# A change to a kernel

A Trainium2 kernel in raw Bass. Each change is traced through the code before it is run; then its result is given, and at the end why.

## The inputs

From the reference program:

~~~python
kernel_name = 'mk_gnn_ffn_d1_gnn_r8_c108a9'
~~~

The reference program's inputs, by name, type and shape:

~~~text
x: float32 [6250, 256]
src: int32 [206250]
dst: int32 [206250]
L0_gnn_W_heads: float32 [8, 64, 256]
L0_gnn_b_heads: float32 [8, 64]
L0_gnn_a_heads: float32 [8, 128]
L0_gnn_g_heads: float32 [8, 64]
L0_gnn_beta_heads: float32 [8, 64]
L0_gnn_W_out: float32 [256, 512]
L0_gnn_b_out: float32 [256]
L0_gnn_a_out: float32 [512]
L0_gnn_g_out: float32 [256]
L0_gnn_beta_out: float32 [256]
L0_ffn_router_w: float32 [8, 256]
L0_ffn_w1: float32 [8, 256, 256]
L0_ffn_b1: float32 [8, 256]
L0_ffn_w2: float32 [8, 256, 256]
L0_ffn_b2: float32 [8, 256]
~~~

## The kernel

This version passes the check below. Parts that the changes do not touch are left out, as marked.

~~~python
import concourse.bass as bass
from concourse import mybir
from contextlib import ExitStack
FP32 = mybir.dt.float32
BF16 = mybir.dt.bfloat16
FP16 = mybir.dt.float16
I32 = mybir.dt.int32
U16 = mybir.dt.uint16
U32 = mybir.dt.uint32
ALU = mybir.AluOpType
ACT = mybir.ActivationFunctionType
AX = mybir.AxisListType
P = 128
NODES = 6250
FEAT = 256
HEADS = 8
HDIM = 64
HD = HEADS * HDIM
# ... lines 19 to 23 left out
BLOCKS = NODES // NB
CHUNK_BLOCKS = 10
CHUNKS = BLOCKS // CHUNK_BLOCKS
assert CHUNKS * CHUNK_BLOCKS == BLOCKS and CHUNK_BLOCKS % 2 == 0 and BLOCKS % 2 == 0 and BLOCKS <= 64
EP = max(p for p in range(1, P + 1) if EDGES % p == 0)
ECOLS = EDGES // EP
EVEN = 112
assert EVEN % 16 == 0 and EVEN < min(NB, EP)
PARTS = 6
PCOLS = ECOLS // PARTS
assert PARTS * PCOLS == ECOLS
PART_TILES = (EP * PCOLS + 2 * (P - 1) * BLOCKS) // P
GROUP = 4
HALVES = 2
MOST_TILES = (EDGES + P * BLOCKS) // P
LANE_GROUPS = 2
STEPS = -(-MOST_TILES // (GROUP * LANE_GROUPS)) * GROUP * LANE_GROUPS
COLS = -(-STEPS // P) * P
GROUPS = STEPS // GROUP
LANE_RING = 2
LANE_CHUNKS = GROUPS // LANE_GROUPS
assert LANE_CHUNKS * LANE_GROUPS == GROUPS
PIECES = 3
DST_LOW = 1024
# ... lines 48 to 58 stand in the diff
assert LANE_CHUNKS % LANE_RING == 0
EXP_SET = "natural_log_exp_and_others"
ROW1 = HD + HEADS
ROW2 = FEAT + 4
class Chain:
    def __init__(self, eng, sem, base=0):
        self.eng, self.sem, self.base, self.n = eng, sem, base, 0
    def mark(self, ins):
        ins.then_inc(self.sem, 1)
        self.n += 1
    def wait(self):
        self.eng.wait_ge(self.sem, self.base + self.n)
def column(ap, width):
    return ap.unsqueeze(2).to_broadcast([ap.shape[0], ap.shape[1], width])
def middle(ap, count):
    return ap.unsqueeze(1).to_broadcast([ap.shape[0], count, ap.shape[1]])
class Beside:
# ... lines 76 to 78 left out
    def upto(self, step):
        while True:
            ready = [(d, n) for n, d in enumerate(self.due) if d is not None and (step is None or d <= step)]
# ... lines 82 to 85 left out
class Stage:
    def __init__(self, nc, ctx, sems, name):
        self.nc, self.ctx, self.sems, self.name = nc, ctx, sems, name
    def sb(self, name, shape, dt=FP32):
        return self.ctx.enter_context(self.nc.sbuf_tensor(f"{self.name}_{name}", shape, dt))
    def ps(self, name, shape, dt=FP32):
        return self.ctx.enter_context(self.nc.psum_tensor(f"{self.name}_{name}", shape, dt))
    def sem(self, name):
        return self.sems.enter_context(self.nc.semaphore(f"{self.name}_{name}"))
    def block(self):
        return self.ctx.enter_context(self.nc.Block())
def constants(nc, ctx, sems):
    st = Stage(nc, ctx, sems, "const")
    k = {
        "ident": st.sb("ident", [P, P]),
        "iota": st.sb("iota", [P, P]),
# ... lines 102 to 105 left out
    with ExitStack() as inner:
        block = inner.enter_context(nc.Block())
        @block.gpsimd
        def _(pool):
            nc.gpsimd.memset(k["ident"][:, :], 0.0).then_inc(zeroed, 1)
            nc.gpsimd.memset(k["eps"][:, :], LN_EPS)
            nc.gpsimd.iota(k["iota"][:, :], pattern=[[1, P]], base=0, channel_multiplier=0,
                           allow_small_or_imprecise_dtypes=True)
            nc.gpsimd.iota(k["iota_p"][:, :], pattern=[[0, 1]], base=0, channel_multiplier=1,
# ... lines 115 to 119 left out
def project_heads(nc, ctx, sems, k, x, w_heads, b_heads, a_heads, table1, s_src1, banks, spare):
    st = Stage(nc, ctx, sems, "proj")
# ... lines 122 to 128 left out
    w_rows = st.sb("w_rows", [P, HD // P, FEAT])
    w_t = st.sb("w_t", [P, KF, HD])
    a_cols = st.sb("a_cols", [P, HD // P, OUT])
    wa = st.sb("wa", [P, KF, OUT])
    b_col = st.sb("b_col", [P, HD // P])
    b_wide = st.sb("b_wide", [P, HD // P, P])
# ... lines 135 to 138 left out
    wide_ps, small_ps, ps_t, ps_h, ps_s = banks
# ... lines 140 to 182 left out
        dve, seq = nc.vector, Chain(nc.vector, s["vec"])
# ... lines 184 to 206 left out
    def scalar():
# ... lines 208 to 213 left out
        act.dma_start(b_row[:, 0:HD], flat_b.partition_broadcast(P)).then_inc(s["b_loaded"], 16)
# ... lines 215 to 217 left out
        for odd in range(PER_COLUMN):
            at = slice(odd * HDIM, (odd + 1) * HDIM)
            for side in range(2):
                first = side * HEADS + odd
                act.dma_start(flat_a[at, first:first + (HD // P - 1) * (OUT + PER_COLUMN) + 1:OUT + PER_COLUMN],
# ... lines 223 to 233 left out
        act.activation(b_row[:, HD:ROW1], ps_t[:, HEADS:OUT], ACT.Copy).then_inc(s["wa_kept"], 1)
# ... lines 235 to 241 left out
        for when, (what, n) in sorted(steps(), key=lambda one: one[0]):
# ... lines 243 to 258 left out
            else:
# ... lines 260 to 264 left out
                act.activation(rows[0:NB, n % ROWS, 0:HD], ps_h[0:NB, :], ACT.Copy)
                act.activation(rows[0:NB, n % ROWS, HD:ROW1], ps_s[0:NB, HEADS:OUT], ACT.Copy)
                act.activation(s_src1[0:NB, n, :], ps_s[0:NB, 0:HEADS], ACT.Copy).then_inc(s["rows_kept"], 1)
    def tensor():
# ... lines 269 to 271 left out
        for f in range(KF):
            for q in range(HD // P):
# ... lines 274 to 276 left out
        for f in range(KF):
            for q in range(HD // P):
                pe.matmul(small_ps[:, f, 0:OUT], w_rows[:, q, f * P:(f + 1) * P], a_cols[:, q, :], start=q == 0, stop=q == HD // P - 1)
        pe.wait_ge(s["b_widened"], 1)
        for q in range(HD // P):
            ins = pe.matmul(ps_t[:, 0:OUT], b_wide[:, q, :], a_cols[:, q, :], start=q == 0, stop=q == HD // P - 1)
# ... lines 283 to 289 left out
        for when, (what, n) in sorted(steps(), key=lambda one: one[0]):
# ... lines 291 to 307 left out
            else:
                for f in range(KF):
                    ins = pe.matmul(ps_s[0:NB, 0:OUT], normed_t[:, n % 2, f, :], wa[:, f, :], start=f == 0, stop=f == KF - 1)
# ... lines 311 to 319 left out
def sort_edges(nc, sems, k, src, dst, node_of, local_of, step_info, first_row, lane_rows, projection):
    with ExitStack() as ctx:
        st = Stage(nc, ctx, sems, "sort")
# ... lines 323 to 328 left out
        place = st.sb("place", [EP, PARTS, 2, PCOLS])
        flat_place = place[:, :, :, :].rearrange("p a h t -> p (a h t)")
# ... lines 331 to 336 left out
        before = st.sb("before", [P, P])
# ... lines 338 to 375 left out
        assert COLS <= 2048 and 64 * (DST_LOW - 1) < 65536
# ... lines 377 to 379 left out
        assert PCOLS % COLUMNS == 0 and COLUMNS % SLOTS == 0
# ... lines 381 to 387 left out
        packed = st.sb("packed", [P, 2, PART_TILES], FP16)
        TB = -(-PART_TILES // P)
        packed_t = st.sb("packed_t", [P, PARTS, TB, 2, P], FP16)
        reached = st.sb("reached", [P, 2, PART_TILES])
        SWEEPS = PCOLS // COLUMNS
        EVACUATED, TURNED, TURNS_OUT = 1, 2, 4
        assert TURNS_OUT < SWEEPS and TB <= 4
        step_of = st.sb("step_of", [P, PARTS * TB])
        QUARTER = COLS // 4
        def later(row, rows, dt):
            at = member_all[:, row * 2 * COLS:(row + rows) * 2 * COLS]
            return at.bitcast(dt).rearrange("p (r s) -> p r s", r=rows)
        goes_to = later(0, 2, FP32)
        route = member_all[:, 0:2 * COLS].bitcast(FP16).rearrange("p (u s) -> p u s", u=2)
# ... lines 402 to 412 stand in the diff
                 "local_made local_turned lane_kept lanes_stored")
        s = {n: st.sem(n) for n in names.split()}
        ps_a, ps_b = st.ps("ps_a", [P, 2, 512]), st.ps("ps_b", [P, 2, 512])
        ps_c, ps_d = st.ps("ps_c", [P, 2, 512]), st.ps("ps_d", [P, 2, 512])
        ps_r = [ps_b, ps_c]
        works, kept = projection(ctx, (ps_b, ps_c, ps_a[:, 1, :], ps_a[:, 0, :], ps_d[:, 1, :]),
                                 member_all[:, X_AT:X_AT + 4 * CHUNK_BLOCKS * FEAT].bitcast(FP32))
        block = st.block()
        @block.sync
        def _(sp):
            for to, edge_ends, there in ((src_i, src, s["src_loaded"]), (dst_i, dst, s["dst_loaded"])):
                by_row = edge_ends.rearrange("(p t) -> p t", p=EP)
                for at in (slice(0, EVEN), slice(EVEN, EP)):
# ... lines 426 to 430 left out
        @block.gpsimd
        def _(pool):
# ... lines 433 to 444 left out
            nc.gpsimd.iota(count_tiles[:, :], pattern=[[1, COLS]], base=0, channel_multiplier=0, **exact)
            nc.gpsimd.iota(count_all_h[:, :], pattern=[[1, COLS]], base=0, channel_multiplier=0, **exact)
            nc.gpsimd.iota(lanes_h[:, :], pattern=[[1, P]], base=0, channel_multiplier=0, **exact)
# ... lines 448 to 473 left out
        @block.vector
        def _(dve):
# ... lines 476 to 481 left out
            seq.mark(nc.vector.tensor_scalar(high[:, :], high[:, :], MAGIC, None, ALU.add))
            seq.wait()
            seq.mark(nc.vector.tensor_scalar(key[:, :], high[:, :], -MAGIC, None, ALU.add))
            seq.wait()
            def take_targets():
                dve.wait_ge(s["dst_loaded"], 32)
                seq.mark(nc.vector.tensor_scalar(scratch_i[:, :], dst_i[:, :], 10, None, ALU.logical_shift_right))
                nc.vector.tensor_scalar(src_i[:, :], dst_i[:, :], DST_LOW - 1, None, ALU.bitwise_and).then_inc(s["dst_used"], 1)
                dve.wait_ge(s["shaped"], 1)
                nc.vector.tensor_copy(before_b[:, :], before[0:EP, :]).then_inc(s["cast"], 1)
            def numbers():
                yield ranked_at(0, 9)
                seq.mark(nc.vector.tensor_scalar(high[:, :], high[:, :], -MAGIC, -float(NB), ALU.add, ALU.mult))
                yield ranked_at(0, 15)
                seq.wait()
                seq.mark(nc.vector.scalar_tensor_tensor(high[:, :], low[:, :], float(P), high[:, :], ALU.add, ALU.add))
                yield ranked_at(0, 23)
                seq.wait()
                seq.mark(nc.vector.scalar_tensor_tensor(high[:, :], scratch_i[:, :], float(P), high[:, :], ALU.mult, ALU.add))
# ... lines 501 to 506 left out
            for part in range(PARTS):
# ... lines 508 to 511 left out
                for b in range(BLOCKS):
                    nc.vector.tensor_scalar(member[:, b * PCOLS:(b + 1) * PCOLS], key[:, cols], float(b), None, ALU.is_equal)\
# ... lines 514 to 519 left out
                seq.mark(nc.vector.tensor_scalar(left_i[:, :], done_i[:, :], P - 1, None, ALU.bitwise_and))
# ... lines 521 to 528 left out
                seq.mark(nc.vector.scalar_tensor_tensor(count_i[:, :], upto[:, PCOLS - 1:PCOLS], float(P - 1), first_edge[:, :],
# ... lines 530 to 538 left out
                seq.mark(nc.vector.scalar_tensor_tensor(first_edge[:, :], first_tile[:, part:part + 1], float(P), first_edge[:, :],
# ... lines 540 to 543 left out
                seq.mark(nc.vector.tensor_scalar(total[:, :], upto[:, :], 1.0 / 512, MAGIC, ALU.mult, ALU.add))
                seq.wait()
                seq.mark(nc.vector.tensor_scalar(start[0:BLOCKS, :], total[0:BLOCKS, :], -MAGIC, 512.0, ALU.add, ALU.mult))
# ... lines 547 to 551 left out
                for pair in range(PAIRS):
# ... lines 553 to 556 left out
                    nc.vector.copy_predicated(place[:, part, :, :], both.bitcast(U16), ps_r[turn % RANKS][0:EP, :, 0:PCOLS])\
# ... lines 558 to 560 left out
            seq.mark(nc.vector.tensor_scalar(count_i[:, :], done[:, :], float(P - 1), None, ALU.add))
# ... lines 562 to 569 left out
            seq.mark(nc.vector.scalar_tensor_tensor(size_key[:, :], tiles_all[:, :], float(P), k["iota_p"][:, :], ALU.mult, ALU.add))
# ... lines 571 to 574 left out
            seq.mark(nc.vector.tensor_tensor(place_i[:, :].rearrange("p (a t) -> p a t", t=PCOLS), place[:, :, 0, :], place[:, :, 1, :],
# ... lines 576 to 579 left out
            seq.mark(nc.vector.tensor_scalar(scratch_i[:, :], place_i[:, :], P - 1, None, ALU.bitwise_and))
# ... lines 581 to 585 left out
            nc.vector.tensor_scalar(at_rank[:, :], k["iota"][:, 0:BLOCKS], rank_of[:, :], None, ALU.is_equal).then_inc(s["is_compared"], 1)
# ... lines 587 to 598 left out
            nc.vector.tensor_scalar(first_row[:, :], ps_a[0:1, 1, 0:BLOCKS], float(NB), None, ALU.mult)
            nc.vector.tensor_copy(tile[:, :], place_i[:, :]).then_inc(s["lane_known"], 1)
            dve.wait_ge(s["lane_known"], 2)
            def place_steps(part):
                dve.wait_ge(s["step_known"], part + 1)
                for t in range(TB):
                    n = part * TB + t
                    w = min(P, PART_TILES - t * P)
                    seq.mark(nc.vector.tensor_scalar(step_of[0:w, n:n + 1], ps_d[0:w, part % 2, t:t + 1], k["iota_p"][0:w, :],
                                                     float(t * P), ALU.add, ALU.add))
# ... lines 609 to 614 left out
                    if slot not in SCALED:
                        nc.vector.tensor_scalar(by_lane[:, slot, 0, :], lanes_h[:, :], lane[:, value_at], low[:, value_at],
                                                ALU.is_equal, ALU.mult)
                        nc.vector.tensor_scalar(by_lane[:, slot, 1, :], lanes_h[:, :], lane[:, value_at], high[:, value_at],
                                                ALU.is_equal, ALU.mult)
                    nc.vector.tensor_scalar(by_tile[:, slot, :], count_tiles_h[:, :], tile[:, value_at], None, ALU.is_equal)\
                        .then_inc(s["slot_made"], 1)
                if part:
                    place_steps(part - 1)
            place_steps(PARTS - 1)
            seq.wait()
            blocks = block_row[:, 1:STEPS + 1]
            last, here = flags[:, 0, 0:STEPS], flags[:, 1, 0:STEPS]
            def by_group(row):
# ... lines 629 to 662 stand in the diff
                seq.mark(nc.vector.tensor_tensor(place, spread, nowhere, ALU.add))
                yield
                firsts, nexts = by_group(blocks)[:, :, 0], by_group(block_row[:, 1 + GROUP:STEPS + 1])[:, :, 0]
                ended, taken_to = flags[:, 0, 0:GROUPS], flags[:, 0, GROUPS:2 * GROUPS]
                seq.mark(nc.vector.tensor_tensor(ended[:, 0:GROUPS - 1], firsts[:, 0:GROUPS - 1], nexts, ALU.not_equal))
# ... lines 668 to 677 stand in the diff
            for n in range(PARTS * TB):
                w = min(P, PART_TILES - n % TB * P)
                if n >= 2:
                    dve.wait_ge(s["route_used"], n - 1)
                nc.vector.tensor_scalar(route[0:w, n % 2, :], count_all_h[0:w, :], step_of[0:w, n:n + 1], None,
                                        ALU.is_equal).then_inc(s["route_made"], 1)
                if n >= 1:
                    next(numbers_of_banks, None)
                if n % 4 == 3:
                    next(numbers_of_banks, None)
            dve.wait_ge(s["route_used"], PARTS * TB)
            for _ in numbers_of_banks:
                pass
            for half, ps in enumerate((ps_a, ps_b)):
                seq.mark(nc.vector.tensor_scalar(final_i[:, 2 * half * QUARTER:2 * (half + 1) * QUARTER].rearrange("p (q t) -> p q t", q=2),
                                                 ps[:, :, 0:QUARTER], 16.0, k["iota_p"][:, :], ALU.mult, ALU.max))
            seq.wait()
            seq.mark(nc.vector.tensor_scalar(part_i[:, :], final_i[:, :], 17, None, ALU.logical_shift_right))
            seq.mark(nc.vector.tensor_scalar(part2_i[:, :], final_i[:, :], 10, P - 1, ALU.logical_shift_right, ALU.bitwise_and))
            seq.wait()
            seq.mark(nc.vector.tensor_scalar(count_tiles[:, :], part_i[:, :], 0.0, NO_NODE, ALU.is_equal, ALU.mult))
            seq.wait()
            nc.vector.tensor_tensor(local_of[:, :], count_tiles[:, :], part2_i[:, :], ALU.add).then_inc(s["local_made"], 1)
            seq.mark(nc.vector.tensor_scalar(final_i[:, :], final_i[:, :], DST_LOW - 1, None, ALU.bitwise_and))
            dve.wait_ge(s["local_made"], 1)
            seq.mark(nc.vector.tensor_scalar(count_tiles[:, :], part_i[:, :], -1.0, 0.0, ALU.add, ALU.max))
            seq.wait()
            seq.mark(nc.vector.scalar_tensor_tensor(node_of[:, :], count_tiles[:, :], float(DST_LOW), final_i[:, :],
                                                    ALU.mult, ALU.add))
            seq.wait()
        @block.scalar
        def _(act):
            nc.scalar.activation(block_row[:, :], k["iota"][0:1, 0:1].to_broadcast([1, STEPS + 2]), ACT.Copy, bias=-1.0)\
# ... lines 711 to 722 left out
            for q in range(4):
                of_step = (ps_c, ps_d)[q // 2][:, q % 2, 0:QUARTER]
                at, n = q * QUARTER, min(QUARTER, STEPS - q * QUARTER)
# ... lines 726 to 759 left out
            for q, ps in enumerate((ps_c[:, 0, :], ps_c[:, 1, :], ps_d[:, 0, :], ps_d[:, 1, :])):
                n = min(4, COLS // P - 4 * q)
                nc.scalar.activation(lane_t[:, 4 * q:4 * q + n, :], ps[:, 0:n * P].rearrange("p (n l) -> p n l", l=P), ACT.Copy)\
                    .then_inc(s["lane_kept"], 1)
        @block.tensor
        def _(pe):
# ... lines 766 to 822 left out
            def sweep_columns(part, first, last):
                for n in range(part * PCOLS + first * COLUMNS, part * PCOLS + last * COLUMNS):
# ... lines 825 to 828 left out
                    for number, ps in enumerate((ps_a, ps_b)):
                        ins = nc.tensor.matmul(ps[:, part % 2, 0:PART_TILES], by_lane[:, slot, number, :], by_tile[:, slot, :],
# ... lines 831 to 852 left out
            for part in range(PARTS):
                if part >= 2:
                    pe.wait_ge(s["packed_made"], part - 1)
                both_numbers = [ps[:, part % 2, 0:PART_TILES] for ps in (ps_a, ps_b)]
                for ps in both_numbers:
                    nc.tensor.matmul(ps, zeros_h[:, 0:P], zeros_h[:, :], start=True, stop=False)
# ... lines 859 to 864 left out
                for ps in both_numbers:
                    ins = nc.tensor.matmul(ps, zeros_h[:, 0:P], zeros_h[:, :], start=False, stop=True)
# ... lines 867 to 881 left out
                                          local_of[:, t * P:(t + 1) * P], k["ident"][:, :])
            ins.then_inc(s["local_turned"], 1)
def takes_by(step):
    return min(step, ALONE * GROUP) + max(0, -(-step // GROUP) - ALONE)
def done_by(rank):
    return STEPS if rank == BLOCKS - 1 else MOST_TILES * (rank + 1) // BLOCKS
AHEAD = 2
LATE = 8
ADDED_LATE = 3
LATE_OUT = LATE + 2 * GROUP
EACH_TURN = {"zeroed": 1, "split": 4, "is_split": 1, "hot_made": GROUPS, "turn_made": GROUPS, "scored": GROUPS, "reduced": GROUPS,
             "added": GROUPS, "leaky": GROUPS, "is_weight": GROUPS, "brought": GROUPS, "ready": STEPS, "summed": STEPS, "taken": takes_by(STEPS)}
def aggregate_heads(nc, sems, k, s, gathered, lanes_in, table, s_src, node_of, local_of, step_info, lane_rows, sums_of, beside):
    with ExitStack() as ctx:
# ... lines 896 to 904 stand in the diff
        hot = st.sb("hot", [P, HOTS, GROUP, P])
        hot_t = st.sb("hot_t", [P, TURNS, GROUP * P], BF16)
        lanes = st.sb("lanes", [P, LANE_RING, LANE_GROUPS * GROUP * P], BF16)
        pieces = st.sb("pieces", [P, BLOCKS, PIECES, heads], BF16)
        rest = hot[:, :, :, :].rearrange("p u j l -> p (u j l)")[:, 0:2 * BLOCKS * heads]\
            .rearrange("p (n b h) -> p n b h", b=BLOCKS, h=heads)
        score = st.sb("score", [P, 3, GROUP, heads])
# ... lines 912 to 918 stand in the diff
        EACH = PIECES * heads
        SCORES_BEHIND = 1
        emptied = st.sem("emptied")
        works = beside(ctx, s["taken"], s["is_split"])
        block = st.block()
        @block.sync
        def _(sp):
            extra = Beside(*(work() for work in works["sync"]))
            for n in range(LANE_CHUNKS):
                extra.upto((n - LANE_RING - 1) * LANE_GROUPS * GROUP)
                if n >= LANE_RING:
                    sp.wait_ge(s["turn_made"], (n - LANE_RING + 1) * LANE_GROUPS)
                first, count = n * LANE_GROUPS * GROUP, LANE_GROUPS * GROUP
# ... lines 932 to 934 left out
            extra.upto(None)
        @block.gpsimd
        def _(pool):
            for g in range(GROUPS):
                for j in range(GROUP):
                    step = g * GROUP + j
                    if g >= RING and j % 2 == 0:
                        pool.wait_ge(s["summed"], (g - RING) * GROUP + j + 2)
                    nc.gpsimd.indirect_dma_start(
                        out=rows[:, g % RING, j, :], out_offset=None, in_=table[:, :],
                        in_offset=bass.IndirectOffsetOnAxis(ap=node_of[:, step:step + 1], axis=0)).then_inc(gathered[g % RING], 16)
        def take_info(g, engine):
            _, (bank, place) = nc.values_load_multi_w_load_instructions(
# ... lines 948 to 960 stand in the diff
        def _(dve):
            seq = Chain(dve, s["split"])
            extra = Beside(*(work() for work in works["vector"]))
            def make_turn(g):
                n, part = g // LANE_GROUPS, g % LANE_GROUPS
                dve.wait_ge(lanes_in[n % LANE_RING], 16 * (n // LANE_RING + 1))
                if g >= TURNS:
                    dve.wait_ge(s["scored"], g - TURNS + 1)
                nc.vector.tensor_scalar(hot_t[:, g % TURNS, :],
                                        lanes[:, n % LANE_RING, part * GROUP * P:(part + 1) * GROUP * P],
                                        k["iota_p"][:, :], None, ALU.is_equal).then_inc(s["turn_made"], 1)
            def make_hot(g):
                if g >= HOTS:
                    dve.wait_ge(s["summed"], (g - HOTS + 1) * GROUP)
                nc.vector.tensor_tensor(hot[:, g % HOTS, :, :], middle(iota[:, :], GROUP),
                                        column(local_of[:, g * GROUP:(g + 1) * GROUP], P), ALU.is_equal)\
                    .then_inc(s["hot_made"], 1)
# ... lines 978 to 984 stand in the diff
                dve.wait_ge(s["reduced"], g + 1)
                nc.vector.tensor_tensor(score[:, g % 3, :, :], score[:, g % 3, :, :],
                                        rows[:, g % RING, :, width:width + heads], ALU.add).then_inc(s["added"], 1)
            def make_leaky(g):
                dve.wait_ge(s["added"], g + 1)
                flat = score[:, g % 3, :, :].rearrange("p j h -> p (j h)")
                nc.vector.scalar_tensor_tensor(flat, flat, SLOPE, flat, ALU.mult, ALU.max).then_inc(s["leaky"], 1)
            def weigh(g, j):
                by_head = rows[:, g % RING, j, 0:width].rearrange("p (h d) -> p h d", h=heads)
                nc.vector.tensor_tensor(by_head, by_head, column(near[:, g % 2, j, :], width // heads), ALU.mult)\
                    .then_inc(s["ready"], 1)
            nc.vector.memset(zeros[:, :], 0.0).then_inc(s["zeroed"], 1)
            nc.vector.tensor_copy(iota[:, :], k["iota"][:, :])
# ... lines 998 to 1007 left out
            for g in range(TURN_AHEAD):
                make_turn(g)
                if g < AHEAD:
                    make_hot(g)
                if 1 <= g <= AHEAD:
# ... lines 1013 to 1015 left out
            for g in range(GROUPS):
                dve.wait_ge(s["is_weight"], g + 1)
                nc.vector.tensor_copy(near[:, g % 2, :, :], weight[:, g % 3, :, :]).then_inc(s["brought"], 1)
                if g + AHEAD < GROUPS:
                    reduce_pieces(g + AHEAD)
                dve.wait_ge(s["brought"], g + 1)
                weigh(g, 0)
                if g + AHEAD < GROUPS:
                    add_target(g + AHEAD)
                extra.upto(g * GROUP)
                weigh(g, 1)
                if g + AHEAD < GROUPS:
                    make_leaky(g + AHEAD)
# ... lines 1029 to 1034 left out
                if g + AHEAD < GROUPS:
                    make_hot(g + AHEAD)
                extra.upto(g * GROUP + 3)
            extra.upto(None)
        @block.scalar
        def _(act):
# ... lines 1041 to 1044 left out
            def take(bank, place, summed, takes):
                here = banks[:, bass.ds(bank, width)]
                act.wait_ge(s["summed"], summed)
                if takes:
                    act.wait_ge(emptied, takes)
                nc.scalar.activation(sums_of[:, bass.ds(place * width, width)], here, ACT.Copy).then_inc(s["taken"], 1)
                act.wait_ge(s["taken"], takes + 1)
                nc.scalar.activation(here, k["iota"][:, 0:1].to_broadcast([P, width]), ACT.Copy, scale=0.0).then_inc(emptied, 1)
            extra = Beside(*(work() for work in works["scalar"]))
            act.preload_act_table_set(EXP_SET)
            for g in range(AHEAD):
                make_weight(g)
            for g in range(ALONE):
                info = flush_info(g, mybir.EngineType.Activation)
                for j in range(GROUP):
                    step = g * GROUP + j
                    take(info[j], info[GROUP + j], step + 1, step)
                    if j == 1:
                        make_weight(g + AHEAD)
                    extra.upto(step)
            for g in range(ALONE, GROUPS):
                if g + AHEAD < GROUPS:
                    make_weight(g + AHEAD)
                for j in range(GROUP - 1):
                    extra.upto(g * GROUP + j)
                bank, place = take_info(g, mybir.EngineType.Activation)
                take(bank, place, (g + 1) * GROUP, takes_by(g * GROUP))
                extra.upto(g * GROUP + GROUP - 1)
            extra.upto(None)
        @block.tensor
        def _(pe):
            pe.wait_ge(s["zeroed"], 1)
            for b in range(SUM_BANKS):
                for q in range(4):
                    nc.tensor.matmul(banks[:, b * 512 + q * P:b * 512 + (q + 1) * P], zeros[:, :], zeros[:, :], start=True, stop=True)
            pe.wait_ge(s["is_split"], 1)
            blocks = {}
            def source_scores(g):
                if g % IDS == 0:
                    first, count = g * GROUP, min(IDS, GROUPS - g) * GROUP
                    _, found = nc.values_load_multi_w_load_instructions(
                        step_info[0:1, first:first + count], engines=(mybir.EngineType.PE,), min_val=0, max_val=BLOCKS - 1,
# ... lines 1087 to 1098 stand in the diff
                _, found = nc.values_load_multi_w_load_instructions(
                    step_info[64:65, first:first + count], engines=(mybir.EngineType.PE,), min_val=0,
                    max_val=(SUM_BANKS - 1) * 512, skip_runtime_bounds_check_because="the sort writes them within bounds")
                return found
            extra = Beside(*(work() for work in works["tensor"]))
            for g in range(SCORE_AHEAD):
                source_scores(g)
            for g in range(GROUPS):
                info = bank_info(g * 2 * GROUP, GROUP)
                if g >= ALONE:
                    pe.wait_ge(emptied, takes_by((g if g < ALONE + BACK + 1 else g - BACK + 1) * GROUP))
# ... lines 1110 to 1117 stand in the diff
                    if j == SCORES_BEHIND and g + SCORE_AHEAD < GROUPS:
                        source_scores(g + SCORE_AHEAD)
                    extra.upto(step)
            extra.upto(None)
def aggregate_out(nc, sems, k, s, gathered, lanes_in, table, s_src, node_of, local_of, step_info, lane_rows, sums_of, beside, loads):
    with ExitStack() as ctx:
        st = Stage(nc, ctx, sems, "out")
        RING, HOTS, TURNS, BANKS = OUT_RING, 6, 10, 3
        BATCH, LEAD = 4, 6
        BATCHES = GROUPS // BATCH
        assert BATCHES * BATCH == GROUPS
        TURN_AHEAD = LEAD + BATCH
        rows = st.sb("rows", [P, RING, GROUP, ROW2])
        hot = st.sb("hot", [P, HOTS, GROUP, P])
        hot_t = st.sb("hot_t", [P, TURNS, GROUP * P], BF16)
        lanes = st.sb("lanes", [P, LANE_RING, LANE_GROUPS * GROUP * P], BF16)
        pieces = st.sb("pieces", [P, BLOCKS, PIECES], BF16)
# ... lines 1135 to 1138 left out
        banks = st.ps("banks", [P, BANKS, HALVES, FEAT])
        ps_s = st.ps("ps_s", [P, 512])
# ... lines 1141 to 1145 left out
        block = st.block()
        def block_ids(engine, first_group):
            first, count = first_group * GROUP, min(BATCH, GROUPS - first_group) * GROUP
            _, found = nc.values_load_multi_w_load_instructions(
                step_info[96:97, first:first + count], engines=(engine,), min_val=0, max_val=BLOCKS - 1,
                skip_runtime_bounds_check_because="the sort writes them within bounds")
            return [nc.s_assert_within(v, 0, BLOCKS - 1, skip_runtime_bounds_check_because="a block") for v in found]
        @block.sync
# ... lines 1154 to 1168 left out
        @block.gpsimd
        def _(pool):
            for g in range(GROUPS):
                for j in range(GROUP):
                    step = g * GROUP + j
                    if g >= RING and j % HALVES == 0:
                        pool.wait_ge(s["summed"], base["summed"] + (g - RING) * GROUP + j + HALVES)
                    nc.gpsimd.indirect_dma_start(
                        out=rows[:, g % RING, j, :], out_offset=None, in_=table[:, :],
                        in_offset=bass.IndirectOffsetOnAxis(ap=node_of[:, step:step + 1], axis=0)).then_inc(gathered[g % RING], 16)
        @block.vector
        def _(dve):
# ... lines 1181 to 1183 left out
            def make_turn(g):
                n, part = g // LANE_GROUPS, g % LANE_GROUPS
                dve.wait_ge(lanes_in[n % LANE_RING], lanes_base + 16 * (n // LANE_RING + 1))
                if g >= TURNS:
                    dve.wait_ge(s["scored"], base["scored"] + (g - TURNS) // BATCH + 1)
                nc.vector.tensor_scalar(hot_t[:, g % TURNS, :],
                                        lanes[:, n % LANE_RING, part * GROUP * P:(part + 1) * GROUP * P],
                                        k["iota_p"][:, :], None, ALU.is_equal).then_inc(s["turn_made"], 1)
            def reduce_pieces(batch):
                dve.wait_ge(s["scored"], base["scored"] + batch + 1)
                nc.vector.tensor_reduce(picked[:, batch % 2, :],
                                        ps_s[:, 0:BATCH * GROUP * PIECES].rearrange("p (j c) -> p j c", c=PIECES),
                                        AX.X, ALU.add).then_inc(s["reduced"], 1)
            def add_target(g):
                dve.wait_ge(gathered[g % RING], gathered_base[g % RING] + (g // RING + 1) * 16 * GROUP)
                dve.wait_ge(s["reduced"], base["reduced"] + g // BATCH + 1)
# ... lines 1200 to 1205 left out
            def weigh(g, j):
                step = g * GROUP + j
                nc.vector.tensor_scalar(hot[:, g % HOTS, j, :], k["iota"][:, :], local_of[:, step:step + 1],
                                        weight[:, g % 3, j:j + 1], ALU.is_equal, ALU.mult).then_inc(s["ready"], 1)
            def add_bank(run):
                for step in range(run * HALVES, (run + 1) * HALVES):
                    if step % (BATCH * GROUP) == 0:
                        places["now"] = block_ids(mybir.EngineType.DVE, step // GROUP)
                    place = places["now"][step % (BATCH * GROUP)]
                    if step % HALVES == 0:
                        dve.wait_ge(s["summed"], base["summed"] + (run + 1) * HALVES)
                    if step:
                        dve.wait_ge(s["taken"], base["taken"] + step)
                    here = sums_of[:, bass.ds(place * FEAT, FEAT)]
                    nc.vector.tensor_tensor(here, banks[:, run % BANKS, step % HALVES, :], here, ALU.add).then_inc(s["taken"], 1)
# ... lines 1221 to 1233 left out
            for g in range(AHEAD):
# ... lines 1235 to 1237 left out
            for g in range(GROUPS + 2):
                if g < GROUPS:
                    dve.wait_ge(s["is_weight"], base["is_weight"] + g + 1)
                    if g >= HOTS:
                        dve.wait_ge(s["summed"], base["summed"] + (g - HOTS + 1) * GROUP)
                    weigh(g, 0)
                if (g + AHEAD + 1) % BATCH == 0 and g + AHEAD + 1 < GROUPS:
                    reduce_pieces((g + AHEAD + 1) // BATCH)
# ... lines 1246 to 1248 left out
                if g + AHEAD < GROUPS:
                    add_target(g + AHEAD)
                if ADDED_LATE <= g * HALVES < STEPS // HALVES + ADDED_LATE:
# ... lines 1252 to 1255 left out
                if g + AHEAD < GROUPS:
                    make_leaky(g + AHEAD)
# ... lines 1258 to 1262 left out
                if ADDED_LATE <= g * HALVES + 1 < STEPS // HALVES + ADDED_LATE:
# ... lines 1264 to 1266 left out
        @block.scalar
        def _(act):
# ... lines 1269 to 1273 left out
            for g in range(AHEAD):
                make_weight(g)
            for g in range(GROUPS):
                extra.upto(g * GROUP)
                if g + AHEAD < GROUPS:
                    make_weight(g + AHEAD)
                extra.upto(g * GROUP + GROUP - 1)
            extra.upto(None)
        @block.tensor
        def _(pe):
            def source_scores(batch):
                blocks = block_ids(mybir.EngineType.PE, batch * BATCH)
                pe.wait_ge(s["turn_made"], base["turn_made"] + (batch + 1) * BATCH)
                if batch:
                    pe.wait_ge(s["reduced"], base["reduced"] + batch)
                flat = pieces[:, :, :].rearrange("p b c -> p (b c)")
                for n in range(BATCH * GROUP):
                    turn = (batch * BATCH + n // GROUP) % TURNS
                    ins = nc.tensor.matmul(ps_s[:, n * PIECES:(n + 1) * PIECES], hot_t[:, turn, n % GROUP * P:(n % GROUP + 1) * P],
                                           flat[:, bass.ds(blocks[n] * PIECES, PIECES)], start=True, stop=True)
# ... lines 1294 to 1298 left out
            for g in range(GROUPS):
                for j in range(GROUP):
                    step, run = g * GROUP + j, (g * GROUP + j) // HALVES
                    if step % HALVES == 0 and run >= BANKS:
                        pe.wait_ge(s["taken"], base["taken"] + (run - BANKS + 1) * HALVES)
                    pe.wait_ge(s["ready"], base["ready"] + step + 1)
                    nc.tensor.matmul(banks[:, run % BANKS, step % HALVES, :], hot[:, g % HOTS, j, :], rows[:, g % RING, j, 0:FEAT],
# ... lines 1306 to 1308 left out
                    extra.upto(step)
            extra.upto(None)
def project_out(nc, ctx, sems, k, taken, src_split, s_src1, sums1, g_heads, beta_heads, w_out, b_out, a_out, first_row, table2, s_src2):
    st = Stage(nc, ctx, sems, "mid")
    OUT = FEAT + 2
    RQ, KQ = FEAT // P, HD // P
    FRONT = KQ * NB
    SHARES = 4
    work = st.sb("work", [P, RQ, HD])
# ... lines 1318 to 1328 left out
    ps_t, ps_h = st.ps("ps_t", [P, 512]), st.ps("ps_h", [P, 512])
# ... lines 1330 to 1334 left out
    def sync():
# ... lines 1336 to 1349 left out
        for rank in range(BLOCKS):
            yield done_by(rank) + LATE + 32
            sp.wait_ge(s["rows_made"], rank + 1)
            _, (first,) = nc.values_load_multi_w_load_instructions(
                first_row[:, rank:rank + 1], engines=(mybir.EngineType.SP,), min_val=0, max_val=NODES - NB,
                skip_runtime_bounds_check_because="the sort writes them within bounds")
            for at in (slice(0, EVEN), slice(EVEN, NB)):
                sp.dma_start(table2[bass.ds(first + at.start, at.stop - at.start), :], rows[at, :]).then_inc(s["stored"], 16)
        yield STEPS + LATE + 44
        sp.wait_ge(s["stored"], 32 * BLOCKS)
    def vector():
        dve, seq = nc.vector, Chain(nc.vector, s["vec"])
# ... lines 1362 to 1378 left out
        for rank in range(BLOCKS):
# ... lines 1380 to 1382 left out
            for h in range(HEADS):
                seq.mark(dve.bn_stats(stats[:, h, :], sums1[0:NB, rank * HD + h * HDIM:rank * HD + (h + 1) * HDIM]))
# ... lines 1385 to 1419 left out
    def scalar():
        act, seq = nc.scalar, Chain(nc.scalar, s["act_seq"])
# ... lines 1422 to 1430 left out
        for rank in range(BLOCKS):
# ... lines 1432 to 1439 left out
            for part in range(SHARES):
# ... lines 1441 to 1444 left out
                for h in range(part * HEADS // SHARES, (part + 1) * HEADS // SHARES):
                    ins = act.activation(normed[:, h * HDIM:(h + 1) * HDIM], sums1[0:NB, rank * HD + h * HDIM:rank * HD + (h + 1) * HDIM],
# ... lines 1447 to 1505 left out
def experts(nc, ctx, sems, k, taken, loaded, weights_loaded, s_src1, sums2, x, g_out, beta_out, router_w, w1_sb, b1, w2_sb, b2, first_row, out):
    st = Stage(nc, ctx, sems, "moe")
# ... lines 1508 to 1523 left out
        st.sb(n, [NB, 1]) for n in ("root_1", "root_2", "newton", "scale_1", "scale_2", "more", "less"))
# ... lines 1525 to 1530 left out
    ps_h = st.ps("ps_h", [P, 2, 512])
    ps_y, ps_x = st.ps("ps_y", [P, 512]), st.ps("ps_x", [P, 512])
# ... lines 1533 to 1536 left out
    names = ("loaded b_loaded vec act_seq vec_body var_1 is_root_1 is_given is_power is_first var_2 is_root_2 is_base is_token turned "
             "turn_kept logits reduced is_prob combined combine_turned combine_kept router_turned router_kept hidden_made hidden_kept "
# ... lines 1539 to 1547 left out
    def first_node(rank):
        _, (node,) = nc.values_load_multi_w_load_instructions(
            first_row[:, rank:rank + 1], engines=(mybir.EngineType.SP,), min_val=0, max_val=NODES - NB,
            skip_runtime_bounds_check_because="the sort writes them within bounds")
# ... lines 1552 to 1587 left out
    def front_vector():
        dve, seq = nc.vector, Chain(nc.vector, s["vec"])
# ... lines 1590 to 1598 left out
        for rank in range(BLOCKS):
# ... lines 1600 to 1646 left out
            dve.tensor_tensor(probs[:, :, :], logits_ps, column(share[:, :], EXPERTS), ALU.subtract).then_inc(s["reduced"], 1)
# ... lines 1648 to 1668 left out
            for n in range(2):
                seq.mark(dve.tensor_tensor(pick[:, n, :, :], middle(k["iota"][0:NB, 0:EXPERTS], 2),
# ... lines 1671 to 1698 left out
    def front_scalar():
        act, seq = nc.scalar, Chain(nc.scalar, s["act_seq"])
# ... lines 1701 to 1703 left out
        for rank in range(BLOCKS):
# ... lines 1705 to 1723 left out
            act.wait_ge(s["reduced"], pair + 1)
# ... lines 1725 to 1820 left out
def build(nc, t):
    with ExitStack() as ctx, ExitStack() as sems:
# ... lines 1823 to 1825 left out
        node_of = shared.sb("node_of", [P, COLS], I32)
        local_of = shared.sb("local_of", [P, COLS])
        step_info = shared.sb("step_info", [P, GROUPS * 2 * GROUP], I32)
        first_row = shared.sb("first_row", [1, BLOCKS], I32)
        s_src2 = shared.sb("s_src2", [P, BLOCKS])
        table1 = nc.dram_tensor("table1", [NODES, ROW1], FP32, kind="Internal").ap()
        table2 = nc.dram_tensor("table2", [NODES, ROW2], FP32, kind="Internal").ap()
        lane_rows = nc.dram_tensor("lane_rows", [COLS, P], BF16, kind="Internal").ap()
        gnn = {n: t["L0_gnn_" + n] for n in ("W_heads b_heads a_heads g_heads beta_heads W_out b_out a_out g_out beta_out").split()}
        ffn = {n: t["L0_ffn_" + n] for n in "router_w w1 b1 w2 b2".split()}
        def projection(inner, banks, spare):
            return project_heads(nc, inner, sems, k, t["x"], gnn["W_heads"], gnn["b_heads"], gnn["a_heads"], table1, s_src1, banks, spare)
        sort_edges(nc, sems, k, t["src"], t["dst"], node_of, local_of, step_info, first_row, lane_rows, projection)
        agg = {n: shared.sem("agg_" + n) for n in EACH_TURN}
# ... lines 1840 to 1846 stand in the diff
            aggregate_heads(nc, sems, k, agg, gathered, lanes_in, table1, s_src1, node_of, local_of, step_info, lane_rows, sums1, project)
        late = Stage(nc, ctx, sems, "late")
        sums2 = late.sb("sums2", [P, BLOCKS * FEAT])
        w1_sb = late.sb("w1", [P, FEAT // P, EXPERTS, FEAT])
        w2_sb = late.sb("w2", [P, FEAT // P, EXPERTS, FEAT])
        loads = [(sb[:, q, :, :], w[:, q * P:(q + 1) * P, :].rearrange("e p f -> p e f"))
                 for sb, w in ((w1_sb, ffn["w1"]), (w2_sb, ffn["w2"])) for q in range(FEAT // P)]
        def mix(inner, taken, loaded, count):
            return experts(nc, inner, sems, k, taken, loaded, count, s_src1, sums2, t["x"], gnn["g_out"], gnn["beta_out"], ffn["router_w"],
                           w1_sb, ffn["b1"], w2_sb, ffn["b2"], first_row, t["out"])
        aggregate_out(nc, sems, k, agg, gathered, lanes_in, table2, s_src2, node_of, local_of, step_info, lane_rows, sums2, mix, loads)
def kernel(**inputs):
    import numpy as np
    import concourse.bacc as bacc
# ... lines 1861 to 1869 left out
~~~

## The check

Each version is built for the chip and then run in the instruction-level simulator with its race detector on. The run must end, and the outputs must be finite and agree with the reference within bounds. A version can fail by a data race, a semaphore race, a deadlock, NaN or inf, wrong values, a read of memory that it has not written, or a refusal by the build. The simulator fills memory that was never written with NaN and refuses most reads of bytes that still belong to an earlier tile.

## Change 1, to the kernel above

~~~diff
--- before.py
+++ after.py
@@ -48,11 +48,10 @@
 MAGIC = 1.5 * 2.0 ** 23
 TILE_SHIFT = P.bit_length() - 1
 assert 1 << TILE_SHIFT == P
-SUM_BANKS = 4
-assert SUM_BANKS & (SUM_BANKS - 1) == 0
-NOWHERES = 2
+SUM_BANKS = 3
+NOWHERES = 1
 ALONE = -(-3 * BLOCKS // GROUP)
-BACK = 3
+BACK = 2
 NOWHERE = 100000.0
 NO_NODE = 1000.0
 HEADS_RING, OUT_RING = 6, 9
@@ -402,11 +401,12 @@
         final_i, part_i, part2_i = (later(r, 1, I32)[:, 0, :] for r in (2, 3, 4))
         flags = later(5, 2, FP32)[0:1, :, :]
         assert GROUP % NOWHERES == 0
-        nowhere = k["iota"][0:1, BLOCKS:BLOCKS + NOWHERES].unsqueeze(1).unsqueeze(1)\
+        nowhere = k["iota"][0:1, BLOCKS - NOWHERES:BLOCKS].unsqueeze(1).unsqueeze(1)\
             .to_broadcast([1, GROUPS, GROUP // NOWHERES, NOWHERES])
         lane_t = st.sb("lane_t", [P, COLS // P, P], BF16)
         block_row = st.sb("block_row", [1, STEPS + 2])
-        turn_i, before_i = part_i[0:1, 0:STEPS], part2_i[0:1, 0:STEPS]
+        before_i = part2_i[0:1, 0:STEPS]
+        third = later(1, 2, FP32)[0:1, :, 0:STEPS]
         names = ("src_loaded dst_loaded zeroed shaped vec is_member counted totals_out placed_start ranked rank_used prefixed "
                  "numbered lane_made scaled slot_made slot_used swept packed_made packed_turned turn_out reach_made step_made "
                  "step_known route_made route_used block_known row_ready laid_out dst_used cast lane_known is_keyed is_spread is_compared picked "
@@ -629,34 +629,36 @@
                 return row.rearrange("p (g j) -> p g j", j=GROUP)
             def numbers_of(row):
                 return step_info[row:row + 1, :].rearrange("p (g k j) -> p g k j", k=2, j=GROUP)
-            def bank_of(info, block):
-                return nc.vector.tensor_scalar(info, by_group(block), SUM_BANKS - 1, 9, ALU.bitwise_and, ALU.logical_shift_left)
             def bank_numbers():
                 dve.wait_ge(s["block_known"], 4)
                 seq.mark(nc.vector.tensor_copy(step_info[96:97, 0:STEPS], blocks))
                 yield
                 seq.mark(nc.vector.tensor_tensor(last, blocks, block_row[:, 2:STEPS + 2], ALU.not_equal))
                 yield
-                seq.mark(nc.vector.tensor_copy(turn_i, blocks))
-                yield
                 seq.wait()
                 seq.mark(nc.vector.scalar_tensor_tensor(before_i, blocks, -1.0, last, ALU.add, ALU.add))
                 yield
-                seq.mark(bank_of(numbers_of(64)[:, :, 0, :], turn_i))
-                yield
-                seq.wait()
-                seq.mark(bank_of(numbers_of(32)[:, :, 0, :], before_i))
-                yield
-                seq.mark(nc.vector.tensor_scalar(turn_i, blocks, 1.0, None, ALU.add))
-                yield
+                for row, of in enumerate((blocks, before_i)):
+                    seq.mark(nc.vector.tensor_scalar(third[:, row, :], of, 1.0 / SUM_BANKS, MAGIC, ALU.mult, ALU.add))
+                    yield
+                seq.wait()
+                for row in range(2):
+                    seq.mark(nc.vector.tensor_scalar(third[:, row, :], third[:, row, :], -MAGIC, -float(SUM_BANKS), ALU.add, ALU.mult))
+                    yield
+                seq.wait()
+                for row, of in enumerate((blocks, before_i)):
+                    seq.mark(nc.vector.scalar_tensor_tensor(third[:, row, :], of, 1.0, third[:, row, :], ALU.add, ALU.add))
+                    yield
+                seq.wait()
+                for row, kept_at in ((0, 64), (1, 32)):
+                    seq.mark(nc.vector.tensor_scalar(numbers_of(kept_at)[:, :, 0, :], by_group(third[:, row, :]), 512.0, None, ALU.mult))
+                    yield
                 spread = here.rearrange("p (g a b) -> p g a b", a=GROUP // NOWHERES, b=NOWHERES)
                 place = numbers_of(32)[:, :, 1, :].rearrange("p g (a b) -> p g a b", b=NOWHERES)
                 seq.mark(nc.vector.tensor_tensor(spread, blocks.rearrange("p (g a b) -> p g a b", a=GROUP // NOWHERES, b=NOWHERES),
                                                  nowhere, ALU.subtract))
                 yield
                 seq.wait()
-                seq.mark(bank_of(numbers_of(64)[:, :, 1, :], turn_i))
-                yield
                 seq.mark(nc.vector.tensor_tensor(here, here, last, ALU.mult))
                 yield
                 seq.wait()
@@ -668,10 +670,10 @@
                 seq.mark(nc.vector.memset(ended[:, GROUPS - 1:GROUPS], 1.0))
                 yield
                 seq.wait()
-                seq.mark(nc.vector.scalar_tensor_tensor(taken_to, firsts, -float(BLOCKS), ended, ALU.add, ALU.mult))
+                seq.mark(nc.vector.scalar_tensor_tensor(taken_to, firsts, 1.0 - BLOCKS, ended, ALU.add, ALU.mult))
                 yield
                 seq.wait()
-                seq.mark(nc.vector.tensor_scalar(numbers_of(32)[:, ALONE:GROUPS, 1, 0], taken_to[:, ALONE:GROUPS], float(BLOCKS), None,
+                seq.mark(nc.vector.tensor_scalar(numbers_of(32)[:, ALONE:GROUPS, 1, 0], taken_to[:, ALONE:GROUPS], BLOCKS - 1.0, None,
                                                  ALU.add))
             numbers_of_banks = bank_numbers()
             dve.wait_ge(s["step_made"], 1)
@@ -896,9 +898,9 @@
         st = Stage(nc, ctx, sems, "heads")
         row, width, heads = ROW1, HD, HEADS
         RING = HEADS_RING
-        HOTS = 3
-        TURNS = 3
-        SCORE_AHEAD = AHEAD + 1
+        HOTS = 4
+        TURNS = 4
+        SCORE_AHEAD = AHEAD + 2
         TURN_AHEAD = SCORE_AHEAD + 1
         IDS = 4
         rows = st.sb("rows", [P, RING, GROUP, row])
@@ -912,7 +914,7 @@
         weight = st.sb("weight", [P, 3, GROUP, heads])
         zeros = st.sb("zeros", [P, P], BF16)
         banks = st.ps("banks", [P, SUM_BANKS * 512])
-        ps_s = st.ps("ps_s", [P, 512])
+        ps_s = st.ps("ps_s", [P, 2, 512])
         ps_k = st.ps("ps_k", [P, 512])
         near = ps_k[:, 0:2 * GROUP * heads].rearrange("p (u j h) -> p u j h", u=2, h=heads)
         iota = ps_k[:, 512 - P:512]
@@ -948,13 +950,13 @@
                 step_info[32:33, g * 2 * GROUP + GROUP - 1:g * 2 * GROUP + GROUP + 1], engines=(engine,), min_val=0,
                 max_val=SUM_BANKS * 512, skip_runtime_bounds_check_because="the sort writes them within bounds")
             return (nc.s_assert_within(bank, 0, (SUM_BANKS - 1) * 512, skip_runtime_bounds_check_because="a bank"),
-                    nc.s_assert_within(place, 0, BLOCKS + NOWHERES - 1, skip_runtime_bounds_check_because="a block or none"))
+                    nc.s_assert_within(place, 0, BLOCKS - 1, skip_runtime_bounds_check_because="a block or none"))
         def flush_info(g, engine):
             _, found = nc.values_load_multi_w_load_instructions(
                 step_info[32:33, g * 2 * GROUP:(g + 1) * 2 * GROUP], engines=(engine,), min_val=0,
                 max_val=SUM_BANKS * 512, skip_runtime_bounds_check_because="the sort writes them within bounds")
             bank = [nc.s_assert_within(v, 0, (SUM_BANKS - 1) * 512, skip_runtime_bounds_check_because="a bank") for v in found[0:GROUP]]
-            place = [nc.s_assert_within(v, 0, BLOCKS + NOWHERES - 1, skip_runtime_bounds_check_because="a block or none")
+            place = [nc.s_assert_within(v, 0, BLOCKS - 1, skip_runtime_bounds_check_because="a block or none")
                      for v in found[GROUP:2 * GROUP]]
             return bank + place
         @block.vector
@@ -978,7 +980,7 @@
             def reduce_pieces(g):
                 dve.wait_ge(s["scored"], g + 1)
                 nc.vector.tensor_reduce(score[:, g % 3, :, :],
-                                        ps_s[:, 0:GROUP * EACH].rearrange("p (j c h) -> p j h c", c=PIECES, h=heads),
+                                        ps_s[:, g % 2, 0:GROUP * EACH].rearrange("p (j c h) -> p j h c", c=PIECES, h=heads),
                                         AX.X, ALU.add).then_inc(s["reduced"], 1)
             def add_target(g):
                 dve.wait_ge(gathered[g % RING], (g // RING + 1) * 16 * GROUP)
@@ -1087,12 +1089,12 @@
                         skip_runtime_bounds_check_because="the sort writes them within bounds")
                     blocks["now"] = [nc.s_assert_within(v, 0, BLOCKS - 1, skip_runtime_bounds_check_because="a block") for v in found]
                 pe.wait_ge(s["turn_made"], g + 1)
-                if g:
-                    pe.wait_ge(s["reduced"], g)
+                if g >= 2:
+                    pe.wait_ge(s["reduced"], g - 1)
                 flat = pieces[:, :, :, :].rearrange("p b c h -> p (b c h)")
                 for j in range(GROUP):
                     of = blocks["now"][g % IDS * GROUP + j]
-                    ins = nc.tensor.matmul(ps_s[:, j * EACH:(j + 1) * EACH], hot_t[:, g % TURNS, j * P:(j + 1) * P],
+                    ins = nc.tensor.matmul(ps_s[:, g % 2, j * EACH:(j + 1) * EACH], hot_t[:, g % TURNS, j * P:(j + 1) * P],
                                            flat[:, bass.ds(of * EACH, EACH)], start=True, stop=True)
                 ins.then_inc(s["scored"], 1)
             def bank_info(first, count):
@@ -1110,8 +1112,8 @@
                 pe.wait_ge(s["hot_made"], g + 1)
                 for j in range(GROUP):
                     step = g * GROUP + j
-                    if g < ALONE and step >= SUM_BANKS - 1:
-                        pe.wait_ge(emptied, step - SUM_BANKS + 2)
+                    if g < ALONE and step >= SUM_BANKS:
+                        pe.wait_ge(emptied, step - SUM_BANKS + 1)
                     pe.wait_ge(s["ready"], step + 1)
                     nc.tensor.matmul(banks[:, bass.ds(info[j], width)], hot[:, g % HOTS, j, :], rows[:, g % RING, j, 0:width],
                                      start=False, stop=True, skip_group_check=True).then_inc(s["summed"], 1)
@@ -1840,7 +1842,7 @@
         gathered = [shared.sem(f"gathered{u}") for u in range(max(HEADS_RING, OUT_RING))]
         lanes_in = [shared.sem(f"lanes_in{u}") for u in range(LANE_RING)]
         with ExitStack() as heads:
-            sums1 = heads.enter_context(nc.sbuf_tensor("sums1", [P, (BLOCKS + NOWHERES) * HD], FP32))
+            sums1 = heads.enter_context(nc.sbuf_tensor("sums1", [P, BLOCKS * HD], FP32))
             def project(inner, taken, src_split):
                 return project_out(nc, inner, sems, k, taken, src_split, s_src1, sums1, gnn["g_heads"], gnn["beta_heads"], gnn["W_out"], gnn["b_out"],
                                    gnn["a_out"], first_row, table2, s_src2)
~~~

### Trace

1. Hunks in order.
 - Constants: `SUM_BANKS` 4 to 3, `NOWHERES` 2 to 1, `BACK` 3 to 2.
 - `nowhere` now reads iota column BLOCKS-1. `turn_i` goes and `third` arrives on `later(1, 2, FP32)`.
 - `bank_numbers`: the mask and shift become a rounding division by 3. The writes to row 64, k=1 go.
 - `taken_to` is rebased by BLOCKS-1.
 - `HOTS`, `TURNS` 3 to 4, `SCORE_AHEAD` 3 to 4, `ps_s` becomes two banks.
 - The asserts on `place` narrow to BLOCKS-1.
 - `reduce_pieces` and `source_scores` use `g % 2`, with the wait on `reduced` relaxed by one.
 - The `emptied` wait is re-expressed in `SUM_BANKS`.
 - `sums1` loses two block slots.

2. Arithmetic of the bank. For block b, `third` = round(b/3), then times -3, then `(of + 1.0) + third`. For b=0: 0, giving 1. b=1: 0.333 rounds to 0, giving 2. b=2: 0.667 rounds to 1, giving 2+1-3=0. b=3: 1, giving 1. `before_i` at the first step may be -1: -0.333 rounds to 0, giving 0. So the bank is (b+1) mod 3, always 0 to 2, and after `512.0` at most 1024. With width 512 that ends at 1536, the size of `banks`. The values are right if every operand is read after it is written.

3. Is a take ever on the bank that PE writes, with only three banks? In the ALONE phase PE at `step` waits `emptied >= step - 2`, so takes 0..step-3 are finished. The old expression, step-4+2, gave the same number, and both start at step 3. Outstanding are takes step-2 and step-1. A take at t empties bank X = b(t) if `last`, else b(t)-1, and in both cases b(t+1) = X+1. Thus b(step) is X+1 or X+2, distinct from X mod 3. No conflict at step 3, in the middle or at the end of the phase.

4. Group phase, `BACK = 2`. At g = ALONE, ALONE+1 and ALONE+2, PE waits for all takes of earlier groups. From ALONE+3 on it waits `takes_by((g-1)*GROUP)`, so only take g-1 is outstanding. That take empties the block before the one which group g starts with, and group g reaches at most X+2 when a block has at least four tiles. ALONE covers 3*BLOCKS steps for the smaller blocks; the size order is made in lines left out. The three banks stay apart.

5. The nowhere slot is now block BLOCKS-1. Dummy takes write empty banks into it. In `take`, each copy after the first is preceded by `act.wait_ge(emptied, takes)`, and each is followed by a wait on `taken`, so writes to one slot are ordered. The final group has `ended` = 1 by memset, so its place is firsts = BLOCKS-1 and the real sum lands last. `done_by(BLOCKS - 1)` is STEPS, so the reader of that rank is scheduled after it. `taken_to` gives (first+1-BLOCKS)*1+BLOCKS-1 = first when ended, BLOCKS-1 otherwise. The top index is BLOCKS*HD - 1, inside `sums1`.

6. Score pipeline. `ps_s` has two full banks. Score g waits `reduced >= g-1`, so reduction g-2 has released bank g%2. Reduction g-1 reads the other bank, so there is no collision of TensorE and VectorE. `TURN_AHEAD` = 5 with `TURNS` = 4: turn 4 waits `scored >= 1`, and PE can score group 0 after turn 0 and `is_split`. In group 0 PE scores group 4 needing `reduced >= 3`; DVE does `reduce_pieces(2)` before `weigh(0, 0)`, so no cycle appears. The refill lines 1029 to 1034 are left out. `hot` is reused after `summed >= (g-3)*GROUP`, consistent with four slots.

7. Space. PSUM: 3+2+1 banks against 4+1+1, unchanged. SBUF: `hot` adds 2048 B, `hot_t` adds 1024 B, `sums1` drops 4096 B per partition, so the total shrinks by 1024 B.

8. Memory of `third`: rows 1 and 2 of the `later` layout. `route` covers row 0 only. Row 2 is `final_i`, written only after the generator is exhausted. Row 1 belonged to `goes_to`; the generator first waits `block_known >= 4` and runs after `step_made`. The lines which use `goes_to` are left out, but the quarters of `block_known` come after the step matmuls. Row 64's k=1 half has no printed reader: `bank_info(g * 2 * GROUP, GROUP)` takes k=0 only.

9. Now the ordering inside `bank_numbers`. The old order was write `before_i`, `bank_of(64)`, then `seq.wait()`, then read `before_i`. The new order is:
 `seq.wait()`; `seq.mark(... before_i, blocks, -1.0, last ...)`; `yield`; then `for row, of in enumerate((blocks, before_i))` with `tensor_scalar(third[:, row, :], of, 1.0 / SUM_BANKS, MAGIC, ...)`; and only afterwards `seq.wait()`.
 Row 1 of that loop reads `before_i`. Is there a wait between its write and this read?

10. Other waits could come from the outer loop, so it is run by hand. n=1: first resume, copy to row 96. n=2: `last`. n=3: `route` 3 is issued, then `seq.wait()` and `before_i`; as 3 % 4 == 3, a second resume issues `third` row 0 from `blocks`. n=4: `dve.wait_ge(s["route_used"], 3)`, `route` 4 is issued, then `third` row 1 reads `before_i`. The value 3 is met by routes 0 to 2, all issued before `before_i`. It says nothing about the `vec` increment of `before_i`. No semaphore therefore orders the read after the write.

11. Does queue order close it? The Trainium skill's VectorE page says that DRAIN does not make a same-engine read after write safe, and names the semaphore as a remedy. It also says that one intervening DVE op removed the stale read in measurement, so the silicon may well give right numbers here. That is a measured effect and no completion ordering. The kernel itself puts a `seq.wait()` or a named wait on such dependencies even with ops between, as in the old `before_i` sequence and `add_target` waiting on `reduced`. A detector working from semaphores would see an unordered pair.

12. The later phases hold: the multiply by -3, the add and the times 512 each follow a `seq.wait()`. The spread and `here` steps keep theirs.

13. Weighing: bank rotation, dummy slot, score double buffer and space all close. What remains is `before_i` written and read on VectorE with no wait, on every schedule, in the sort, before the aggregation runs. The forecast is a data race on `before_i`; the doubt is whether the detector counts intervening instructions as an order.

Verdict before the run: it fails with a data race (chance of passing: 17 in 100).

### Result

The version failed with a data race.

~~~text
RaceCondition: Single-core race (core 0)
READ(sort_member) without proper synchronization with prior op WRITE(sort_member) which is DVE instruction #3677, but this READ is only synchronized with DVE instructions through #3675.
Prior Instruction I-8137 : DVE TensorScalarPtr wait:S[sort_vec]>=137 out=[dt.int32@sort_member_set+6656:[[12000, 1], [1, 1664]]] in=[dt.float32@sort_block_row_set+1:[[1666, 1], [1, 1664]], -1, dt.float32@sort_member_set+8320:[[12000, 1], [1, 1664]]] op0=AluOpType.add reverse0=False op1=AluOpType.add reverse1=False apply_transpose=False is_tensor_scalar_addr=False is_scalar_tensor_tensor=True is_tensor_tensor_scan=False negate_second_output=False  update:S[sort_vec]++1
Current Instruction I-8141 : DVE TensorScalarPtr out=[dt.float32@sort_member_set+3328:[[12000, 1], [1, 1664]]] in=[dt.int32@sort_member_set+6656:[[12000, 1], [1, 1664]], 0.3333333333333333, 12582912] op0=AluOpType.mult reverse0=False op1=AluOpType.add reverse1=False apply_transpose=False is_tensor_scalar_addr=False is_scalar_tensor_tensor=False is_tensor_tensor_scan=False negate_second_output=False  update:S[sort_vec]++1
~~~

## Trying a fix

Step 9 found it and step 10 excluded the other waits. DVE instruction #3677 is the `before_i` write (I-8137, offset 6656); I-8141 is its `third` row 1 read, ordered only through #3675. A `seq.wait()` must stand between them; the later `third` passes already have theirs.

~~~diff
--- before.py
+++ after.py
@@ -639,4 +639,5 @@
                 seq.mark(nc.vector.scalar_tensor_tensor(before_i, blocks, -1.0, last, ALU.add, ALU.add))
                 yield
+                seq.wait()
                 for row, of in enumerate((blocks, before_i)):
                     seq.mark(nc.vector.tensor_scalar(third[:, row, :], of, 1.0 / SUM_BANKS, MAGIC, ALU.mult, ALU.add))
~~~

The added wait counts the `vec` increment of `before_i`, so both reads of it in the `third` loops follow its completion. It changes no count, yield or space, and waits only on earlier VectorE marks, so it cannot deadlock. What remains is a fault that the early stop hid: the aggregation with three banks, `BACK = 2` and the two-bank `ps_s` has not been checked, and its refill lines are left out. Chance of passing: 86 in 100.

The patched version passed the check.

The pass confirms that the missing wait was the reported race and that no further fault showed in the simulator; the patched version was not run on a chip. The patch cures the fault. Row 0 of `third`, which reads `blocks` alone, now also waits for `before_i`. The three banks, `BACK = 2` and the two-bank `ps_s` passed together, and no run tested them alone.

## Why change 1 failed

On VectorE a later instruction may use an earlier one's result only after an explicit drain, or after a wait that cannot pass before the producer has completed: one that counts the producer's increment, or an increment ordered after it. The detector applies that rule to the two instructions here, and the Trainium skill's VectorE page names the semaphore as a remedy. Before the change, the `seq.wait()` after the row 64 `bank_of` supplied that wait.

Harm on a chip is unclear (not run): operations stand between the pair, and the page's measured effect of an intervening one is no guarantee.

The trace in hindsight. Steps 9 and 10 decided it: no wait in the generator or the outer loop covers `before_i` before its first reader. The doubt in step 13, whether intervening instructions count as an order for the checker, is settled: they do not. Whether silicon would read stale data stays open. Step 4 rested on the left-out size order, step 6 on left-out refill lines and step 8 on left-out uses of `goes_to`; the patched version leaves those lines unchanged and passed, so the simulator raised no objection to them. The trace named no second fault, and the pass showed none.

To carry over. When a sequence of VectorE operations linked by a marked semaphore chain is rewritten, check that each operand written by an earlier operation still has, before its first new reader, a wait that cannot pass before that write has completed. A wait on another semaphore serves only if it counts an increment ordered after the write; here the wait on `route_used` counted only routes issued before `before_i`. Other operations in between gave this checker no order.
